# A change to a kernel

A Trainium2 kernel in raw Bass. Each change is traced through the code before it is run; then its result is given, and at the end why.

## The inputs

From the reference program:

~~~python
kernel_name = 'mk_pixart_resid_d2_seqx_r8_7ea5da'
~~~

The reference program's inputs, by name, type and shape:

~~~text
x: float32 [2, 512, 128]
cond_1024: float32 [2, 128]
ctx_1024: float32 [2, 77, 128]
mask_BxS_bf0: bool [2, 512]
mask_BxS2_bf0: bool [2, 77]
L0_xcond_attn1_wq: float32 [128, 1024]
L0_xcond_attn1_wk: float32 [128, 1024]
L0_xcond_attn1_wv: float32 [128, 1024]
L0_xcond_attn1_wo: float32 [1024, 128]
L0_xcond_attn1_bo: float32 [128]
L0_xcond_attn2_wq: float32 [128, 1024]
L0_xcond_attn2_wk: float32 [128, 1024]
L0_xcond_attn2_wv: float32 [128, 1024]
L0_xcond_attn2_wo: float32 [1024, 128]
L0_xcond_attn2_bo: float32 [128]
L0_xcond_ff_w1: float32 [128, 1024]
L0_xcond_ff_b1: float32 [1024]
L0_xcond_ff_w2: float32 [512, 128]
L0_xcond_ff_b2: float32 [128]
L0_xcond_norm1_w: float32 [128, 256]
L0_xcond_norm1_b: float32 [256]
L0_xcond_norm2_w: float32 [128, 256]
L0_xcond_norm2_b: float32 [256]
L0_xcond_norm3_w: float32 [128, 256]
L0_xcond_norm3_b: float32 [256]
L0_ffn_positions: int32 [128]
L0_ffn_theta: float32 [32]
L0_ffn_gamma1: float32 [128]
L0_ffn_gamma2: float32 [128]
L0_ffn_q_w: float32 [128, 1024]
L0_ffn_q_b: float32 [1024]
L0_ffn_k_w: float32 [128, 1024]
L0_ffn_k_b: float32 [1024]
L0_ffn_v_w: float32 [128, 1024]
L0_ffn_v_b: float32 [1024]
L0_ffn_o_w: float32 [1024, 128]
L0_ffn_o_b: float32 [128]
L0_ffn_router_w: float32 [128, 31]
L0_ffn_router_b: float32 [31]
L0_ffn_sh_w1: float32 [128, 128]
L0_ffn_sh_b1: float32 [128]
L0_ffn_sh_w2: float32 [128, 128]
L0_ffn_sh_b2: float32 [128]
L0_ffn_re_w1: float32 [31, 128, 128]
L0_ffn_re_b1: float32 [31, 128]
L0_ffn_re_w2: float32 [31, 128, 128]
L0_ffn_re_b2: float32 [31, 128]
L1_xcond_n1_w: float32 [6, 256, 128]
L1_xcond_n1_b: float32 [6, 256]
L1_xcond_n2_w: float32 [6, 256, 128]
L1_xcond_n2_b: float32 [6, 256]
L1_xcond_n3_w: float32 [6, 256, 128]
L1_xcond_n3_b: float32 [6, 256]
L1_xcond_qkv_w: float32 [6, 384, 128]
L1_xcond_so_w: float32 [6, 128, 128]
L1_xcond_cq_w: float32 [6, 128, 128]
L1_xcond_ck_w: float32 [6, 128, 128]
L1_xcond_cv_w: float32 [6, 128, 128]
L1_xcond_co_w: float32 [6, 128, 128]
L1_xcond_f1_w: float32 [6, 512, 128]
L1_xcond_f1_b: float32 [6, 512]
L1_xcond_f2_w: float32 [6, 128, 512]
L1_xcond_f2_b: float32 [6, 128]
L1_ffn_gate_w: float32 [64, 128]
L1_ffn_gate_bias: float32 [64]
L1_ffn_We_gate: float32 [64, 128, 64]
L1_ffn_We_up: float32 [64, 128, 64]
L1_ffn_We_down: float32 [64, 64, 128]
L1_ffn_Ws_gate: float32 [128, 64]
L1_ffn_Ws_up: float32 [128, 64]
L1_ffn_Ws_down: float32 [64, 128]
~~~

## The kernel

This version passes the check below. Parts that the changes do not touch are left out, as marked.

~~~python
from contextlib import ExitStack
import numpy as np
import concourse.bass as bass
from concourse import mybir
ALU = mybir.AluOpType
ACT = mybir.ActivationFunctionType
AX = mybir.AxisListType
F32 = mybir.dt.float32
BF16 = mybir.dt.bfloat16
I32 = mybir.dt.int32
U8 = mybir.dt.uint8
P = 128
B = 2
S = 512
TB = S // P
T = B * TB
CTX = 77
H = 16
DH = 64
PAIRS = H // 2
LAYERS = 6
HD = 8
# ... lines 23 to 29 stand in the diff
E_R = 31
EW = 2 * P + 1
TOPK_PAD = 40
E_D = 64
F_D = 64
G_D = 8
PAIR_D = E_D // 2
class Chain:
    def __init__(self, eng, sem):
        self.eng, self.sem, self.base, self.n = eng, sem, 0, 0
    def step(self, ins):
        ins.then_inc(self.sem, 1)
        self.n += 1
        return ins
    def after(self, ins):
        self.step(ins)
        self.eng.wait_ge(self.sem, self.base + self.n)
# ... lines 47 to 53 left out
def rstd_steps(c, dve, m, n, rms):
# ... lines 55 to 57 left out
    for _ in range(3):
# ... lines 59 to 73 left out
    for _ in range(3):
# ... lines 75 to 78 left out
def norm_steps(c, dve, m, src, dst, n, rms=False, row=None, apart=None):
    if apart:
        dve.sem_inc(apart, 1)
# ... lines 82 to 84 left out
    if apart:
        dve.sem_inc(apart, 1)
# ... lines 87 to 97 left out
    for bank in banks:
# ... lines 99 to 102 left out
def build(nc, a, debug=None):
    ctx = ExitStack()
    with ctx:
        def sb(name, shape, dt=F32):
            return ctx.enter_context(nc.sbuf_tensor(name, shape, dt))
        taken = []
        def sem(name):
            taken.append(nc.alloc_semaphore(name=name))
            return taken[-1]
# ... lines 112 to 116 left out
        m.sb, m.sem = sb, sem
        m.x = sb("x", [P, T, P])
        m.y = sb("y", [P, T, P])
        m.xn = sb("xn", [P, T, P])
        m.hT = sb("hT", [P, B, S])
        m.st = sb("st", [P, T, 6])
        m.mv = sb("mv", [P, T, 2])
        m.lnv = sb("lnv", [P, T])
        m.lnt = sb("lnt", [P, T])
        m.lnu = sb("lnu", [P, T])
        m.rs = sb("rs", [P, T])
# ... lines 128 to 135 left out
        m.ps = ctx.enter_context(nc.psum_tensor("ps", [P, 8, 512], F32))
        m.big = sb("big", [P, E_MOE * EW])
        m.pair = sb("pair", [P, 4 * S])
        m.cn = sb("cn", [P, T * P])
# ... lines 140 to 144 left out
        e.gates = m.cn[:, 0:T * E_MOE].rearrange("p (t e) -> p t e", e=E_MOE)
        e.b2 = m.cn[0:E_MOE, T * E_MOE:T * E_MOE + P]
        e.rw, e.rb = sb("rw", [P, E_R]), sb("rb", [P, E_R])
        with nc.sbuf_tensor("B_cos", [P, S], F32) as m.cos, nc.sbuf_tensor("B_sin", [P, S], F32) as m.sin, \
# ... lines 149 to 155 stand in the diff
                return finish(nc, a, m)
            stage_b(nc, a, m, e)
        next_stage()
        if debug == "B":
# ... lines 160 to 163 left out
def finish(nc, a, m):
    stored = m.sem("stored")
    with nc.Block() as block:
        @block.sync
        def _(sp):
            sp.dma_start(a["out"].rearrange("(t p) d -> p t d", p=P), m.x[:]).then_inc(stored, 16)
            sp.wait_ge(stored, 16)
# ... lines 171 to 181 left out
class Opening:
    def __init__(self, m, a, loads):
        self.m, self.a, self.loads = m, a, loads
        self.tables_loaded, self.x_loaded, self.cond_loaded, self.rows_loaded, self.ctx_loaded, self.ident_set, \
            self.ident_made, self.emb_done, self.order, self.aff_ready, self.reduced, self.zeroed, \
            self.masked, self.row_order = \
            (m.sem("start_" + s) for s in ("tables_loaded", "x_loaded", "cond_loaded", "rows_loaded", "ctx_loaded",
                                           "ident_set", "ident_made", "emb_done", "order", "aff_ready", "reduced",
                                           "zeroed", "masked", "row_order"))
        self.angle_chain = Chain(None, self.reduced)
        self.inner = [Norm(m, f"A0n{b}", b, src=m.x, dst=m.y) for b in range(B)]
# ... lines 193 to 197 left out
    def sync(self, sp):
# ... lines 199 to 203 left out
        sp.dma_start(m.theta[:], a["theta"]).then_inc(self.tables_loaded, 16)
# ... lines 205 to 240 left out
    def vector(self, dve):
# ... lines 242 to 253 left out
        dve.sem_inc(self.aff_ready, 1)
# ... lines 255 to 299 left out
def norm_block(nc, m, name, k=None, first=None, add_row=None, rms_row=None, to_y=False,
               first_only=False, loads=None, later=None):
    order = m.sem(name + "_order")
    xn_ready, turned, hT_ready = m.sem(name + "_xn"), m.sem(name + "_turned"), m.sem(name + "_hT")
    emb_done, tables = m.sem(name + "_emb"), m.sem(name + "_tables")
    with nc.Block() as block:
# ... lines 306 to 308 left out
        def _(dve):
            c = Chain(dve, order)
            if first:
                norm_steps(c, dve, m, lambda t: m.x[:, t, :], lambda t: m.y[:, t, :], T)
            row = None if rms_row is None else m.rows[:, rms_row, :]
            source = m.x if first_only else m.y
            norm_steps(c, dve, m, lambda t: source[:, t, :], lambda t: m.xn[:, t, :], T, rms_row is not None, row)
            dve.sem_inc(xn_ready, 1)
            if later is not None:
                dve.wait_ge(emb_done, 1)
                set_affine(c, dve, m, m.normb, 3, 18)
            if to_y:
                c.after(dve.tensor_copy(m.y[:], m.xn[:]))
            if add_row is not None:
                c.after(dve.tensor_tensor(m.y[:], m.y[:],
                                          m.rows[:, add_row:add_row + 1, :].broadcast_to([P, T, P]), ALU.add))
        @block.tensor
        def _(pe):
            if later is not None:
                embed(pe, m, later, 18, emb_done)
            pe.wait_ge(xn_ready, 1)
            for b in range(B):
                for t in range(TB):
                    last = pe.transpose(m.ps[:, b, t * P:(t + 1) * P], m.xn[:, b * TB + t, :], m.ident[:])
                last.then_inc(turned, 1)
        @block.scalar
        def _(act):
            if later is not None:
                act.activation(m.sin[:], m.sin[:], ACT.Sin).then_inc(tables, 1)
                act.activation(m.cos[:], m.cos[:], ACT.Sin).then_inc(tables, 1)
                act.wait_ge(tables, 2)
                act.activation(m.sin[:], m.sin[:], ACT.Copy, scale=m.theta[:, 1:2]).then_inc(tables, 1)
                act.activation(m.cosq, m.cos[:], ACT.Copy, scale=0.125).then_inc(tables, 1)
                act.wait_ge(tables, 4)
                act.activation(m.sinq, m.sin[:], ACT.Copy, scale=0.125).then_inc(tables, 1)
            for b in range(B):
                act.wait_ge(turned, b + 1)
                if k is None:
                    act.activation(m.hT[:, b, :], m.ps[:, b, :], ACT.Copy).then_inc(hT_ready, 1)
                else:
                    act.activation(m.hT[:, b, :], m.ps[:, b, :], ACT.Identity, bias=m.aff[:, k, 1, b:b + 1],
                                   scale=m.aff[:, k, 0, b:b + 1]).then_inc(hT_ready, 1)
class Norm:
    def __init__(self, m, name, b, k=None, rms_row=None, add_row=None, src=None, dst=None):
        self.m, self.b, self.k, self.rms_row, self.add_row = m, b, k, rms_row, add_row
        self.src, self.dst = m.y if src is None else src, m.xn if dst is None else dst
        self.order, self.xn_ready, self.turned, self.hT_ready = \
            (m.sem(f"{name}_{s}") for s in ("order", "xn_ready", "turned", "hT_ready"))
# ... lines 357 to 366 left out
    def root(self, dve, part):
        m, c = self.m, self.c
        if part == 0:
            seed_steps(c, dve, m, TB, self.rms_row is not None)
# ... lines 371 to 375 left out
    def apply(self, dve):
        m, b, c = self.m, self.b, self.c
        for t in range(TB):
            k = b * TB + t
            if self.rms_row is not None:
                ins = dve.scalar_tensor_tensor(self.dst[:, k, :], self.src[:, k, :], m.rs[:, t:t + 1], m.rows[:, self.rms_row, :],
                                               ALU.mult, ALU.mult)
            else:
                ins = dve.tensor_scalar(self.dst[:, k, :], self.src[:, k, :], m.mv[:, t, 0:1], m.rs[:, t:t + 1],
                                        ALU.subtract, ALU.mult)
            c.after(ins) if t == TB - 1 else c.step(ins)
        dve.sem_inc(self.xn_ready, 1)
        if self.add_row is not None:
# ... lines 389 to 396 left out
    def copy(self, act, source):
        m, b, k = self.m, self.b, self.k
        if k is None:
            return act.activation(m.hT[:, b, :], source, ACT.Copy)
        return act.activation(m.hT[:, b, :], source, ACT.Identity, bias=m.aff[:, k, 1, b:b + 1],
                              scale=m.aff[:, k, 0, b:b + 1])
# ... lines 403 to 409 stand in the diff
    ring = Mem()
# ... lines 411 to 417 stand in the diff
    S_BANK, PV_BANK, RING = 0, 6, (4, 5, 7)
    keys = lambda t: (t + 1) * P if causal else S
# ... lines 420 to 428 stand in the diff
            return [(("p", i, 0), (0, 1))]
        return [(("p", i, 0), (0,)), (("p", i, 1), (1,))]
    def arrived(eng, key):
        bank, use = place[key]
        eng.wait_ge(filled[bank], use)
        return bank
    def drained(eng, key):
        bank, use = place[key]
        eng.wait_ge(emptied[bank], use)
    ring.arrived, ring.drained = arrived, drained
    with nc.sbuf_tensor(name + "_q", [P, 3, S], F32) as qT, \
            nc.sbuf_tensor(name + "_k", [P, 3, S], F32) as kT, \
            nc.sbuf_tensor(name + "_rot", [P, 2, 2, S], F32) as rot, \
            nc.sbuf_tensor(name + "_v", [P, 4, TB, P], F32) as v, \
            nc.sbuf_tensor(name + "_nm", [P, 2, 2], F32) as nm, \
            nc.sbuf_tensor(name + "_sums", [P, 2, 2], F32) as sums, \
            nc.sbuf_tensor(name + "_inv", [P, 2, 2], F32) as inv, \
            nc.sbuf_tensor(name + "_p", [P, 2, 2, S], F32) as prob, \
            nc.sbuf_tensor(name + "_pT", [P, 2, TB, 2, S], F32) as probT, \
            nc.sbuf_tensor(name + "_cT", [P, 2, S], F32) as cT, nc.Block() as block:
        if opening is not None:
            opening.memory(rot[:].rearrange("p i r s -> p (i r s)"))
            block.sync(opening.sync)
        if opening is not None or rope is not None:
            @block.gpsimd
            def _(pool):
                if opening is not None:
                    opening.gpsimd(pool)
                    opening.masks(pool)
# ... lines 458 to 468 stand in the diff
            weight = lambda n, col: w[:, n % PAIRS, col:col + P]
            uses, turns, begun = dict.fromkeys(RING, 0), [], []
            def fill(key):
                bank = RING[len(turns) % len(RING)]
# ... lines 473 to 479 left out
            def project(n, what):
                if n not in begun:
                    begun.append(n)
                    for (first, _), loaded in zip(W_PARTS, w_loaded):
                        if first == n:
                            pe.wait_ge(loaded, 16)
                    if n == PAIRS and opening is not None:
                        drained(pe, "turn_norm")
                bank = fill((what, n))
                if what == "v":
                    for t in range(TB):
                        last = pe.matmul(ps[:, bank, t * P:(t + 1) * P], lhsT=hT(n)[:, t * P:(t + 1) * P],
                                         rhs=weight(n, WV), start=True, stop=True)
                else:
                    last = pe.matmul(ps[:, bank, :], lhsT=weight(n, column[what]), rhs=hT(n), start=True, stop=True)
                last.then_inc(filled[bank], 1)
            def scores(i):
                n, t = divmod(i, TB)
                if t == 0:
                    if rope is None:
                        drained(pe, ("q", n))
                        drained(pe, ("k", n))
                    else:
                        pe.wait_ge(q_ready, n + 1)
                        pe.wait_ge(k_ready, n + 1)
# ... lines 505 to 507 left out
                for h in range(2):
                    last = pe.matmul(ps[:, first + h, 0:keys(t)], lhsT=qT[half(h), n % 3, t * P:(t + 1) * P],
                                     rhs=kT[half(h), n % 3, 0:keys(t)], start=True, stop=not causal)
                if causal:
# ... lines 512 to 514 left out
                last.then_inc(s_done, 1)
            def turn(i):
                n, t = divmod(i, TB)
                pe.wait_ge(p_ready, 2 * (i + 1))
                for key, heads in turned(i):
                    bank = fill(key)
                    for j, h in enumerate(heads):
# ... lines 522 to 526 left out
            def weigh(n, kt):
                if kt == 0:
                    drained(pe, ("v", n))
                    for t in (TB - 2, TB - 1):
                        for key, _ in turned(n * TB + t):
# ... lines 532 to 535 left out
                for h in range(2):
                    last = pe.matmul(ps[half(h), PV_BANK, q0:S], lhsT=v[:, n % 4, kt, half(h)],
                                     rhs=probT[:, n % 2, kt, h, q0:S], start=kt == 0, stop=kt == TB - 1)
                last.then_inc(pv_done, 1)
            def project_out(n):
                pe.wait_ge(cT_ready, n + 1)
                bank = fill(("out", n))
                for t in range(TB):
                    last = pe.matmul(ps[:, bank, t * P:(t + 1) * P], lhsT=cT[:, n % 2, t * P:(t + 1) * P],
                                     rhs=weight(n, WO), start=True, stop=True)
# ... lines 546 to 557 stand in the diff
                if i + 2 < STEPS:
                    scores(i + 2)
# ... lines 560 to 568 stand in the diff
                    bank = fill("turn_norm")
                    opening.outer[1].turn(pe, ps[:, bank, :]).then_inc(filled[bank], 1)
                if tail is not None:
                    tail.tensor(pe, n, t, ring)
            project_out(N - 2)
            for kt in range(TB):
                weigh(N - 1, kt)
            project_out(N - 1)
        @block.scalar
        def _(act):
            def copy_v(n):
                bank = arrived(act, ("v", n))
                if n >= 4:
# ... lines 582 to 587 stand in the diff
                if i >= 2:
                    for key, _ in turned(i - 2):
                        arrived(act, key)
                for h in range(2):
                    act.activation(prob[:, i % 2, h, 0:keys(t)], ps[:, S_BANK + 2 * (i % 2) + h, 0:keys(t)], ACT.Exp,
                                   bias=nm[:, i % 2, h:h + 1], accum_out=sums[:, i % 2, h:h + 1]).then_inc(exp_done, 1)
            def copy_turned(i):
                n, t = divmod(i, TB)
# ... lines 596 to 603 left out
            def copy_context(n):
# ... lines 605 to 607 left out
                if rope is None:
                    ins = act.activation(cT[:, n % 2, :], ps[:, PV_BANK, :], ACT.Copy)
                else:
                    ins = act.activation(cT[:, n % 2, :], ps[:, PV_BANK, :], ACT.Identity,
                                         bias=bias[:, n % PAIRS, BIAS_V:BIAS_V + 1])
# ... lines 613 to 626 stand in the diff
                if i + 2 < STEPS:
                    exps(i + 2)
                if opening is not None and (n, t) == (PAIRS - 4, 3):
                    bank = arrived(act, "turn_norm")
                    opening.outer[1].copy(act, ps[:, bank, :]).then_inc(emptied[bank], 1)
                if tail is not None:
                    tail.scalar(act, n, t, ring)
            copy_context(N - 2)
            copy_context(N - 1)
        @block.vector
        def _(dve):
            c = Chain(dve, inverted)
            if opening is not None:
                opening.vector(dve)
            def copy_qk(n, i):
                bank = arrived(dve, ("qk"[i], n))
                if n >= 3:
                    dve.wait_ge(s_done, (n - 2) * TB)
                if i == 0:
                    ins = dve.tensor_scalar(qT[:, n % 3, :], ps[:, bank, :], SCALE, None, ALU.mult)
# ... lines 647 to 665 stand in the diff
                dve.wait_ge(s_done, i + 1)
                dve.tensor_reduce(nm[:, i % 2, :], ps[:, first:first + 2, 0:keys(t)], AX.X, ALU.max, negate=True)\
                    .then_inc(max_done, 1)
            def weights(i):
                n, t = divmod(i, TB)
# ... lines 671 to 675 left out
            def add_out(n):
                bank = arrived(dve, ("out", n))
                if n % PAIRS:
                    drained(dve, ("out", n - 1))
                b = n // PAIRS
# ... lines 681 to 698 stand in the diff
                    weights(i + 1)
                if t == 0 and n >= 3:
                    add_out(n - 3)
                    if n - 3 == PAIRS - 1 and tail is not None:
                        drained(dve, ("out", PAIRS - 1))
                if opening is not None:
# ... lines 705 to 707 left out
                if tail is not None:
                    tail.vector(dve, n, t, ring)
            for n in range(N - 3, N):
                add_out(n)
def cross_attention_block(nc, m, name, w, w_loaded, out, head, tail):
    sem = lambda s: m.sem(f"{name}_{s}")
    ones_zeroed, consts_set = sem("ones_zeroed"), sem("consts_set")
    kp_done, vp_done, k_ready, v_ready = sem("kp_done"), sem("vp_done"), sem("k_ready"), sem("v_ready")
    q_done, q_ready, s_done, max_done, split_order = \
        (sem(s) for s in ("q_done", "q_ready", "s_done", "max_done", "split_order"))
    nm_ready, nm_turned, nmT_ready = sem("nm_ready"), sem("nm_turned"), sem("nmT_ready")
    st_done, exp_done, den_done, pv_done, inverted, cn_ready = \
        (sem(s) for s in ("st_done", "exp_done", "den_done", "pv_done", "inverted", "cn_ready"))
    out_done, oT_ready, o_turned, y_added = sem("out_done"), sem("oT_ready"), sem("o_turned"), sem("y_added")
    TAIL_ADDED = 1
    WQ, WK, WV, WO = (P * i for i in range(4))
    N = B * PAIRS
    SCALE = 0.125
    S_BANK, ST_BANK, PV_BANK, DEN_BANK, OUT_BANK, MISC = 0, 2, 4, 5, 6, 7
    CONSTS = 4
    half = lambda h: slice(DH * h, DH * (h + 1))
    ps = m.ps
    with nc.sbuf_tensor(name + "_q", [P, 3, S], F32) as qT, \
            nc.sbuf_tensor(name + "_k", [P, PAIRS, B, CTX], F32) as kT, \
            nc.sbuf_tensor(name + "_v", [CTX, B, PAIRS, P], F32) as v, \
            nc.sbuf_tensor(name + "_nm", [P, 2, 2, TB], F32) as nm, \
            nc.sbuf_tensor(name + "_nmp", [P, TB, P], BF16) as nmp, \
            nc.sbuf_tensor(name + "_nmT", [P, 2, S], BF16) as nmT, \
            nc.sbuf_tensor(name + "_ones2", [P, CTX], BF16) as ones2, \
            nc.sbuf_tensor(name + "_ones", [P, DH], F32) as ones, \
            nc.sbuf_tensor(name + "_p", [CTX, 2, 2, S], F32) as prob, \
            nc.sbuf_tensor(name + "_den", [P, S], F32) as den, \
            nc.sbuf_tensor(name + "_cn", [P, 2, S], F32) as cn, \
            nc.sbuf_tensor(name + "_oT", [P, S], F32) as oT, nc.Block() as block:
        @block.gpsimd
        def _(pool):
            pool.memset(ones2[:], 0.0).then_inc(ones_zeroed, 1)
            pool.memset(nmp[:], 0.0).then_inc(consts_set, 1)
            pool.memset(ones[:], 1.0).then_inc(consts_set, 1)
            pool.wait_ge(ones_zeroed, 1)
            pool.wait_ge(consts_set, 2)
            for h in range(2):
                pool.memset(ones2[DH * h:DH * h + 2, :], 1.0).then_inc(consts_set, 1)
                pool.wait_ge(consts_set, 3 + h)
        @block.tensor
        def _(pe):
            weight = lambda n, col: w[:, n % PAIRS, col:col + P]
            def queries(n):
                if n == 0:
                    pe.wait_ge(v_ready, 2 * B)
                elif n == 1:
                    pe.wait_ge(q_ready, 1)
# ... lines 760 to 763 left out
            def scores(n):
                b, p = divmod(n, PAIRS)
                pe.wait_ge(q_ready, n + 1)
# ... lines 767 to 773 left out
                last.then_inc(s_done, 1)
            def turn_max(n):
                pe.wait_ge(nm_ready, n + 1)
                pe.wait_ge(q_ready, min(n + 2, N))
# ... lines 778 to 822 left out
            for p in range(PAIRS):
                if p in (2, 4, 6):
                    pe.wait_ge(k_ready, p // 2)
# ... lines 826 to 829 left out
            for b in range(B):
                for q in range(2):
                    pe.matmul(ps[0:CTX, 4 + 2 * b + q, :], lhsT=m.ctxT[:, b, :],
                              rhs=w[:, 4 * q:4 * q + 4, WV:WV + P], start=True, stop=True).then_inc(vp_done, 1)
# ... lines 834 to 836 left out
            pe.wait_ge(k_ready, PAIRS // 2)
# ... lines 838 to 856 left out
            pe.wait_ge(max_done, N)
# ... lines 858 to 862 left out
        def _(act):
            def copy_q(n):
                act.wait_ge(q_done, n + 1)
                act.activation(qT[:, n % 3, :], ps[:, MISC, :], ACT.Copy).then_inc(q_ready, 1)
            def copy_max(n):
                act.wait_ge(nm_turned, n + 1)
                act.activation(nmT[:, n % 2, :], ps[:, MISC, 0:S // 2].bitcast(BF16), ACT.Copy).then_inc(nmT_ready, 1)
            def exps(n):
                act.wait_ge(st_done, n + 1)
                if n >= 2:
                    act.wait_ge(pv_done, n - 1)
                act.activation(prob[:, n % 2, :, :], ps[0:CTX, ST_BANK:ST_BANK + 2, :], ACT.Exp, scale=SCALE)\
                    .then_inc(exp_done, 1)
            def copy_out(b):
                act.wait_ge(out_done, (b + 1) * PAIRS)
                act.activation((oT, out)[b][:], ps[:, OUT_BANK, :], ACT.Copy).then_inc(oT_ready, 1)
            for b in range(B):
                for q in range(2):
                    act.wait_ge(vp_done, 2 * b + q + 1)
                    act.activation(v[:, b, 4 * q:4 * q + 4, :],
                                   ps[0:CTX, 4 + 2 * b + q, :].rearrange("p (k d) -> p k d", d=P), ACT.Copy)\
                        .then_inc(v_ready, 1)
            copy_q(0)
            copy_q(1)
            copy_max(0)
            for u in range(N):
                if u + 2 < N:
                    copy_q(u + 2)
                exps(u)
                if u + 1 < N:
                    copy_max(u + 1)
                if u == 2:
                    act.wait_ge(head.turned, 1)
                    head.copy(act, ps[:, OUT_BANK, :]).then_inc(head.hT_ready, 1)
                if u == PAIRS + 1:
                    copy_out(0)
            act.wait_ge(tail.turned, 1)
            tail.copy(act, ps[:, S_BANK, :]).then_inc(tail.hT_ready, 1)
            copy_out(1)
        @block.vector
        def _(dve):
            c = Chain(dve, split_order)
            def row_max(n):
                dve.wait_ge(s_done, n + 1)
# ... lines 907 to 931 left out
            for i in range(PAIRS // 2):
                dve.wait_ge(kp_done, i + 1)
                dve.tensor_copy(kT[:, 2 * i:2 * i + 2, :, :], ps[:, i % 2, 0:2 * B * CTX]
                                .rearrange("p (k b c) -> p k b c", k=2, b=B)).then_inc(k_ready, 1)
# ... lines 936 to 966 left out
def stage_a(nc, a, m):
    w1_loaded = [m.sem(f"A1_w_loaded{i}") for i in range(3)]
    w2_loaded = [m.sem(f"A2_w_loaded{i}") for i in range(3)]
    later_loaded = m.sem("later_loaded")
    C4 = 4
    sem = lambda s: m.sem("A3_" + s)
    loaded, g_done, a_done, gelu_done, u_ready, f_done, y_added = \
        (sem(s) for s in ("loaded", "g_done", "a_done", "gelu_done", "u_ready", "f_done", "y_added"))
    norm2 = [Norm(m, f"A2n{b}", b, k=1, add_row=R_BO2) for b in range(B)]
    norm3 = [Norm(m, f"A3n{b}", b, k=2, add_row=R_FB2) for b in range(B)]
    with nc.sbuf_tensor("A_out", [P, S], F32) as out, nc.sbuf_tensor("A3_w1", [P, 8 * P], F32) as w1, nc.sbuf_tensor("A3_b1", [P, 8], F32) as b1, \
            nc.sbuf_tensor("A3_w2", [P, C4, P], F32) as w2:
        with nc.sbuf_tensor("A1_w", [P, PAIRS, 4 * P], F32) as w_self, \
                nc.sbuf_tensor("A2_w", [P, PAIRS, 4 * P], F32) as w_cross:
            def loads(sp):
# ... lines 982 to 987 left out
                sp.dma_start(m.bias[:], a["B_bias"]).then_inc(later_loaded, 16)
# ... lines 989 to 1014 left out
def feed_forward_a(nc, m, w1, b1, w2, loaded, g_done, a_done, gelu_done, u_ready, f_done, y_added, later_loaded,
                   out, head):
    C4 = 4
    o_turned, out_added = m.sem("A3_o_turned"), m.sem("A3_out_added")
    with nc.sbuf_tensor("A3_g", [P, 2, S], F32) as g, nc.sbuf_tensor("A3_u", [P, B, C4, S], F32) as u, \
            nc.Block() as block:
        @block.sync
        def _(sp):
            sp.wait_ge(later_loaded, 32)
        @block.tensor
        def _(pe):
            for t in range(TB):
                last = pe.transpose(m.ps[:, 6, t * P:(t + 1) * P], out[:, t * P:(t + 1) * P], m.ident[:])
            last.then_inc(o_turned, 1)
            pe.wait_ge(loaded, 48)
            for b in range(B):
                if b:
                    pe.wait_ge(head.hT_ready, 1)
                for i in range(C4):
                    n = b * C4 + i
                    if n >= 2:
                        pe.wait_ge(gelu_done, n - 1)
                    pe.matmul(m.ps[:, n % 2, :], lhsT=w1[:, (C4 + i) * P:(C4 + i + 1) * P], rhs=m.hT[:, b, :],
                              start=True, stop=True).then_inc(g_done, 1)
                    if n >= 2:
                        pe.wait_ge(u_ready, n - 1)
                    pe.matmul(m.ps[:, 2 + n % 2, :], lhsT=w1[:, i * P:(i + 1) * P], rhs=m.hT[:, b, :],
                              start=True, stop=True).then_inc(a_done, 1)
                if b == 0:
                    head.turn(pe, m.ps[:, 7, :]).then_inc(head.turned, 1)
                for t in range(TB):
                    for i in range(C4):
                        if t == 0:
                            pe.wait_ge(u_ready, b * C4 + i + 1)
                        last = pe.matmul(m.ps[:, 4 + b, t * P:(t + 1) * P], lhsT=u[:, b, i, t * P:(t + 1) * P],
                                         rhs=w2[:, i, :], start=i == 0, stop=i == C4 - 1)
                last.then_inc(f_done, 1)
        @block.scalar
        def _(act):
            act.wait_ge(loaded, 48)
            for n in range(B * C4):
                act.wait_ge(g_done, n + 1)
                if n >= 2:
                    act.wait_ge(u_ready, n - 1)
                act.activation(g[:, n % 2, :], m.ps[:, n % 2, :], ACT.Gelu,
                               bias=b1[:, C4 + n % C4:C4 + n % C4 + 1]).then_inc(gelu_done, 1)
                if n == C4 - 1:
                    act.wait_ge(head.turned, 1)
                    head.copy(act, m.ps[:, 7, :]).then_inc(head.hT_ready, 1)
        @block.vector
        def _(dve):
            dve.wait_ge(o_turned, 1)
            y = m.y[:, TB:2 * TB, :]
            dve.tensor_tensor(y, y, m.ps[:, 6, :].rearrange("p (t d) -> p t d", t=TB), ALU.add).then_inc(out_added, 1)
            dve.wait_ge(out_added, 1)
            head.begin(dve)
            head.stats(dve)
            dve.wait_ge(loaded, 48)
            for b in range(B):
                for i in range(C4):
                    n = b * C4 + i
                    dve.wait_ge(gelu_done, n + 1)
                    dve.wait_ge(a_done, n + 1)
                    dve.scalar_tensor_tensor(u[:, b, i, :], m.ps[:, 2 + n % 2, :], b1[:, i:i + 1], g[:, n % 2, :],
                                             ALU.add, ALU.mult).then_inc(u_ready, 1)
                    if n < 2:
                        head.root(dve, 2 * n)
                        head.root(dve, 2 * n + 1)
                    if n == 2:
                        head.apply(dve)
            c = Chain(dve, y_added)
            for b in range(B):
                dve.wait_ge(f_done, b + 1)
                y, x = m.y[:, b * TB:(b + 1) * TB, :], m.x[:, b * TB:(b + 1) * TB, :]
                c.after(dve.tensor_tensor(y, y, m.ps[:, 4 + b, :].rearrange("p (t d) -> p t d", t=TB), ALU.add))
                c.after(dve.tensor_tensor(x, x, y, ALU.add))
B_CHUNK = 4
def stage_b(nc, a, m, e):
    w_loaded = m.sem("B_w_loaded")
    wa_loaded = [m.sem(f"B1_w_loaded{i}") for i in range(3)]
    def loads(sp):
        load_pairs(sp, wa, a["B_w"], wa_loaded)
        for i in range(E_MOE // B_CHUNK):
            part = slice(i * B_CHUNK, (i + 1) * B_CHUNK)
            sp.dma_start(e.w[:, part, :], a["B_ew"][part].rearrange("e p c -> p e c")).then_inc(w_loaded, 16)
# ... lines 1100 to 1106 stand in the diff
        tail = batch0_tail(m, e, Router(m, "B3", e, small, 0), w_loaded)
        self_attention_block(nc, m, "B1", wa, wa_loaded, rope=((m.cosq, m.sinq), (m.cos[:], m.sin[:])), bias=m.bias, tail=tail)
EXPERT_LOADS = E_MOE // B_CHUNK + 3
ROUTER_SMALL = TB * (E_R + 1 + 2 * TOPK_PAD + 8 + 1)
class Router(Norm):
    def __init__(self, m, name, e, small, b):
        super().__init__(m, name, b, rms_row=R_G2)
        self.e = e
        self.logits_done, self.l_ready, self.e_done, self.gates_ready, self.g_turned, self.gT_ready = \
            (m.sem(f"{name}_{s}") for s in ("logits_done", "l_ready", "e_done", "gates_ready", "g_turned", "gT_ready"))
# ... lines 1117 to 1163 left out
def batch0_tail(m, e, r, w_loaded):
    tail = Mem()
    ps = m.ps
# ... lines 1167 to 1184 left out
    def vector(dve, u, kt, ring):
# ... lines 1186 to 1193 left out
        if (u, kt) == (PAIRS + 5, 2):
# ... lines 1195 to 1197 left out
            dve.sem_inc(ring.emptied[bank], 1)
# ... lines 1199 to 1450 left out
        for half in range(2):
# ... lines 1452 to 1530 left out
def stage_c(nc, a, m, e_b):
    with ExitStack() as held:
# ... lines 1533 to 1539 left out
        cross.validc, cross.bias = sb("validc", [CTX, B]), sb("biasx", [CTX, B])
# ... lines 1541 to 1549 left out
        rot = first[:, 0:4 * S].rearrange("p (i k s) -> p i k s", i=2, k=2)
# ... lines 1551 to 1583 left out
        ps = m.ps
        SCALE = 1.0 / float(np.sqrt(np.float32(HD)))
        S_BANK, ST_BANK, PV_BANK, RING = 0, 2, 4, (5, 6, 7)
        (const_loaded, consts_made, consts_set, rows_ready, rows_stacked, w_loaded0, w_loaded1, filled0, filled1,
# ... lines 1588 to 1592 left out
         bias_added, seeded, cross_loaded, kc_ready, sel_made) = \
            (m.sem("C_" + n) for n in
# ... lines 1595 to 1602 left out
        (d_small, d_w_loaded0, d_w_loaded1, dn_ready, d_order, w_ready, gT_ready, sel_set, dsel_made, gate_done, up_done,
         wb_done, silu_done, mid_done, h_ready, down_done, acc_ready) = \
            (m.sem("D_" + n) for n in
# ... lines 1606 to 1608 left out
        y_added = m.sem("C_y_added")
# ... lines 1610 to 1615 left out
        emptied = {0: emptied0, 1: emptied1, 2: emptied2, 3: emptied3, 4: emptied4, 5: emptied5, 6: emptied6, 7: emptied7}
        place = {}
        def arrived(eng, key):
            bank, use = place[key]
            eng.wait_ge(filled[bank], use)
            return bank
        def drained(eng, key):
            bank, use = place[key]
            eng.wait_ge(emptied[bank], use)
# ... lines 1625 to 1635 left out
        with nc.Block() as block:
            @block.tensor
            def _(pe):
                uses, turns = dict.fromkeys(filled, 0), []
                def take(key, bank):
                    uses[bank] += 1
                    place[key] = bank, uses[bank]
                    if uses[bank] > 1:
                        pe.wait_ge(emptied[bank], uses[bank] - 1)
                    return bank
# ... lines 1646 to 1726 left out
                def project(key, n, norm, col):
                    drained(pe, norm)
                    bank = fill(key)
                    pe.matmul(ps[:, bank, :], lhsT=weight(n, col), rhs=hT[:], start=True, stop=True)\
                        .then_inc(filled[bank], 1)
# ... lines 1732 to 1887 left out
                def enter(b, e):
# ... lines 1889 to 1908 left out
                    if e:
# ... lines 1910 to 1915 left out
                        half, pair = divmod(e - 1, PAIR_D // 2)
# ... lines 1917 to 1988 left out
            def _(sp):
# ... lines 1990 to 1997 left out
                def stack(n, i, part):
                    dst = (qs, ks)[i]
                    for r, combo in enumerate(COMBOS):
                        if combo[i] == part:
                            sp.dma_start(dst[r:P:8, n % B, :, :], parts[:, i, part, :]).then_inc(stacked, 16)
# ... lines 2003 to 2068 left out
            def _(pool):
# ... lines 2070 to 2075 left out
                def step(n, s):
                    b, at = n % B, GPSIMD[n % B]
                    if s in at["ADD_K"]:
                        for r in range(2):
                            drained(pool, ("k", n, r))
                        pool.tensor_tensor(full[:, 1, :], rot[:, 1, 0, :], rot[:, 1, 1, :], ALU.add).then_inc(k_sum, 1)
# ... lines 2082 to 2110 left out
                def spread_gates():
# ... lines 2112 to 2114 left out
                    for part in range(3):
                        for half in range(2):
# ... lines 2117 to 2120 left out
                            pool.wait_ge(dsel_made, 2 * part + half + 1)
# ... lines 2122 to 2128 left out
            def _(act):
# ... lines 2130 to 2159 left out
                def step(n, s):
# ... lines 2161 to 2205 left out
                    for q in hits(at["EXP_X"], s):
# ... lines 2207 to 2210 left out
                        for r in range(4):
                            bank = arrived(act, ("stx", n, q, r))
                            act.activation(probx[:, q % 2, r, :], ps[0:CTX, bank, :], ACT.Exp,
                                           bias=cross.bias[:, b:b + 1], scale=SCALE).then_inc(emptied[bank], 1)
# ... lines 2215 to 2221 left out
                    for i in hits(at["GELU"], s):
                        bank = arrived(act, ("ff", n, i))
                        act.activation(u[:, i, :], ps[:, bank, :], ACT.Gelu,
                                       bias=w[:, layer(n) % 2, LB1 + i:LB1 + i + 1]).then_inc(emptied[bank], 1)
# ... lines 2226 to 2233 left out
                def expert(k):
# ... lines 2235 to 2237 left out
                    act.activation(e_b.h[:, k % 2, :], ps[:, bank, :], ACT.Gelu,
                                   bias=e_b.w[:, k % E_MOE, 2 * P:2 * P + 1]).then_inc(emptied[bank], 1)
# ... lines 2240 to 2275 left out
            def _(dve):
# ... lines 2277 to 2328 left out
                def step(n, s):
# ... lines 2330 to 2348 left out
                    if s in at["ADD_Q"]:
                        for r in range(2):
                            drained(dve, ("q", n, r))
                        dve.tensor_tensor(full[:, 0, :], rot[:, 0, 0, :], rot[:, 0, 1, :], ALU.add).then_inc(q_sum, 1)
# ... lines 2353 to 2525 left out
                def consts(i):
                    if i == 0:
# ... lines 2528 to 2532 left out
                        dve.sem_inc(rows_ready, 1)
# ... lines 2534 to 2537 left out
                    else:
# ... lines 2539 to 2545 left out
                        if i == CONST_PARTS - 1:
                            dve.sem_inc(consts_made, CONSTS_MADE)
                def apart(name, b, e):
# ... lines 2549 to 2558 left out
                    elif name == "shift_b":
                        bank = arrived(dve, ("logits_b", b))
                        rt.shift(dve, ps[:, bank, :])
                        dve.sem_inc(emptied[bank], 1)
# ... lines 2563 to 2582 left out
                    elif name == "norm":
# ... lines 2584 to 2588 left out
                        dve.sem_inc(dn_ready, 1)
# ... lines 2590 to 2595 left out
                    elif name == "step":
# ... lines 2597 to 2602 left out
                        if e == 0:
# ... lines 2604 to 2606 left out
                            dve.sem_inc(h_ready, 1)
# ... lines 2608 to 2623 left out
                for late, what in merged(VECTOR, early_plan["DVE"] + plan["DVE"]):
                    if late:
                        apart(*what)
                    else:
                        step(*what)
                for b in range(B):
                    drained(dve, ("da", b))
def kernel(**inputs):
# ... lines 2632 to 2641 left out
    return r.results[0]["out"].reshape(B, S, P)
def lay_out(i):
    cat, stack = np.concatenate, np.stack
    out = {"x": i["x"].reshape(B * S, P), "condT": i["cond_1024"].T,
           "ctxT": i["ctx_1024"].transpose(2, 0, 1)}
    a, c = "L0_xcond_", "L1_xcond_"
    nw = [i[f"{a}norm{k}_w"] for k in (1, 2, 3)] + [i[f"{c}n{k}_w"][l].T for l in range(LAYERS) for k in (1, 2, 3)]
    nb = [i[f"{a}norm{k}_b"] for k in (1, 2, 3)] + [i[f"{c}n{k}_b"][l] for l in range(LAYERS) for k in (1, 2, 3)]
    out["norm_w"] = cat(nw, 1)
    out["norm_b"] = stack(nb).reshape(21, 2, P).transpose(2, 0, 1)
    f = "L0_ffn_"
    out["rows"] = cat([stack([i[a + "attn1_bo"], i[a + "attn2_bo"], i[a + "ff_b2"], i[f + "o_b"],
                              i[f + "gamma1"], i[f + "gamma2"]]), i[c + "f2_b"]])
    def pairs(o, *projections):
        cols = lambda x: x.reshape(P, PAIRS, P)
        first = [cols(x) for x in projections]
        return cat(first[:3] + [o.reshape(PAIRS, P, P).transpose(1, 0, 2)] + first[3:], 2)
    for n, s in (("A1_w", "attn1_"), ("A2_w", "attn2_")):
        q, k, v, o = (i[a + s + x] for x in ("wq", "wk", "wv", "wo"))
        out[n] = pairs(o, q, k, v)
# ... lines 2662 to 2678 stand in the diff
    w2 = cat([i[f + "re_w2"], i[f + "sh_w2"][None]])
    b1 = cat([i[f + "re_b1"], i[f + "sh_b1"][None]])
    out["B_ew"] = cat([w1, w2, b1[:, :, None]], 2)
    out["B_b2"] = cat([i[f + "re_b2"], i[f + "sh_b2"][None]])
    row = np.arange(P)
# ... lines 2684 to 2690 left out
    for l in range(LAYERS):
        q, k, v = i[c + "qkv_w"][l].reshape(3, P, P)
        so, cq, ck, cv, co = (i[c + n + "_w"][l] for n in ("so", "cq", "ck", "cv", "co"))
        layers.append(cat([q[place].T, q[turned].T, k[place].T, k[turned].T, v.T, so.T, cq[placex].T, cq[turnedx].T,
                           co.T, i[c + "f1_w"][l].T,
                           i[c + "f2_w"][l].T.reshape(4, P, P).transpose(1, 0, 2).reshape(P, 4 * P),
                           i[c + "f1_b"][l].reshape(4, P).T], 1))
        cross.append(cat([ck[placex].T, ck[turnedx].T, cv.T], 1))
    out["C_w"] = stack(layers)
    out["C_wx"] = stack(cross, 1)
    out["C_slot"] = (row[:, None] % 32 // HD == np.arange(4)).astype(np.float32)
    inv = (1.0 / np.float32(10000.0) ** (np.arange(HD // 2, dtype=np.float32) / np.float32(HD // 2)))
    angle = np.arange(S, dtype=np.float32)[:, None] * inv.astype(np.float32)
    for name, d in (("", dim), ("x", dimx)):
        side = np.where(d < HD // 2, np.float32(-1), np.float32(1))
        out["C_cos" + name] = np.cos(angle).T[d % (HD // 2)]
        out["C_sin" + name] = np.sin(angle).T[d % (HD // 2)] * side[:, None]
    ms, mc = i["mask_BxS_bf0"], i["mask_BxS2_bf0"]
    out["mask_rows"], out["maskc_rows"] = ms, mc
    out["mask_cols"] = ms.reshape(B, TB, P).transpose(2, 0, 1)
    out["maskc_cols"] = mc.T
    d = "L1_ffn_"
    out["D_gw"], out["D_gb"] = i[d + "gate_w"].T, i[d + "gate_bias"]
    side_by_side = lambda w: w.reshape(PAIR_D, 2, P, F_D).transpose(0, 2, 1, 3).reshape(PAIR_D, P, P)
    out["D_ew"] = stack([side_by_side(i[d + "We_gate"]), side_by_side(i[d + "We_up"]),
                         i[d + "We_down"].reshape(PAIR_D, P, P)], 2)
    wide = lambda w: cat([w, w], 1)
    down = i[d + "Ws_down"]
    out["D_ws"] = stack([wide(i[d + "Ws_gate"]), wide(i[d + "Ws_up"]), cat([down, down], 0)], 1)
    return {n: np.ascontiguousarray(x) for n, x in out.items()}
~~~

## The check

Each version is built for the chip and then run in the instruction-level simulator with its race detector on. The run must end, and the outputs must be finite and agree with the reference within bounds. A version can fail by a data race, a semaphore race, a deadlock, NaN or inf, wrong values, a read of memory that it has not written, or a refusal by the build. The simulator fills memory that was never written with NaN and refuses most reads of bytes that still belong to an earlier tile.

## Change 1, to the kernel above

~~~diff
--- before.py
+++ after.py
@@ -23,7 +23,7 @@
 EPS = 1e-5
 NEG = -1.0e30
 RSQRT_MAGIC = 0x5F3759DF
-BIAS_V = 4
+BIAS_Q, BIAS_K, BIAS_V = range(3)
 R_BO1, R_BO2, R_FB2, R_OB, R_G1, R_G2, R_F2B = range(7)
 ROWS = 6 + LAYERS
 E_MOE = 32
@@ -149,7 +149,7 @@
                 nc.sbuf_tensor("B_theta", [P, 2], F32) as m.theta, \
                 nc.sbuf_tensor("maskq", [P, P], BF16) as m.maskq, nc.sbuf_tensor("maskk", [P, P], BF16) as m.maskk, \
                 nc.sbuf_tensor("normw_later", [P, 18 * 2 * P], F32) as m.normw_later, \
-                nc.sbuf_tensor("B1_bias", [P, PAIRS, 5], F32) as m.bias:
+                nc.sbuf_tensor("B1_bias", [P, PAIRS, 3], F32) as m.bias:
             stage_a(nc, a, m)
             next_stage()
             if debug == "A":
@@ -403,7 +403,9 @@
 def self_attention_block(nc, m, name, w, w_loaded, rope=None, bias=None, tail=None, opening=None):
     causal = rope is not None
     sem = lambda s: m.sem(f"{name}_{s}")
-    roped, q_ready, k_ready = sem("roped"), sem("q_ready"), sem("k_ready")
+    raw_ready, cos_done, sin_done, q_ready, k_ready = \
+        (sem(s) for s in ("raw_ready", "cos_done", "sin_done", "q_ready", "k_ready"))
+    swapped = [sem("q_swapped"), sem("k_swapped")]
     s_done, max_done, exp_done, inverted, p_ready = \
         (sem(s) for s in ("s_done", "max_done", "exp_done", "inverted", "p_ready"))
     pv_done, cT_ready = sem("pv_done"), sem("cT_ready")
@@ -411,7 +413,7 @@
     ring.filled = {bank: sem(f"filled{bank}") for bank in (4, 5, 7)}
     ring.emptied = {bank: sem(f"emptied{bank}") for bank in (4, 5, 7)}
     filled, emptied, place = ring.filled, ring.emptied, {}
-    WQ, WK, WV, WO, WQR, WKR = (P * i for i in range(6))
+    WQ, WK, WV, WO = (P * i for i in range(4))
     N = B * PAIRS
     STEPS = N * TB
     SCALE = 0.125
@@ -420,9 +422,7 @@
     first_q = lambda kt: kt * P if causal else 0
     half = lambda h: slice(DH * h, DH * (h + 1))
     ps = m.ps
-    pieces = ("q", "qr", "k", "kr") if causal else ("q", "k")
-    column = {"q": WQ, "qr": WQR, "k": WK, "kr": WKR}
-    at_step = (("q", "qr"), ("k", "kr"), ("v",), ()) if causal else (("q",), ("k",), ("v",), ())
+    column = {"q": WQ, "k": WK}
     def turned(i):
         n, t = divmod(i, TB)
         if 2 * keys(t) <= S:
@@ -458,11 +458,23 @@
                 if rope is not None:
                     for n in range(N):
                         for i, (dst, ready) in enumerate(((qT, q_ready), (kT, k_ready))):
-                            pool.wait_ge(roped, n * 4 + 2 * i + 2)
-                            if n >= 3:
-                                pool.wait_ge(s_done, (n - 2) * TB)
-                            pool.tensor_tensor(dst[:, n % 3, :], rot[:, i, 0, :], rot[:, i, 1, :], ALU.add)\
+                            turned_rows = rot[:, i, 1, :]
+                            pool.wait_ge(swapped[i], 32 * (n + 1))
+                            pool.tensor_tensor(turned_rows, turned_rows, rope[i][1], ALU.mult).then_inc(sin_done, 1)
+                            pool.wait_ge(sin_done, 2 * n + i + 1)
+                            pool.wait_ge(cos_done, 2 * n + i + 1)
+                            pool.tensor_tensor(dst[:, n % 3, :], dst[:, n % 3, :], turned_rows, ALU.add)\
                                 .then_inc(ready, 1)
+        if rope is not None:
+            @block.sync
+            def _(sp):
+                for n in range(N):
+                    for i, ready in enumerate((q_ready, k_ready)):
+                        sp.wait_ge(raw_ready, 2 * n + i + 1)
+                        if n:
+                            sp.wait_ge(ready, n)
+                        for r in range(2):
+                            sp.dma_start(rot[r:P:2, i, 1, :], rot[1 - r:P:2, i, 0, :]).then_inc(swapped[i], 16)
         @block.tensor
         def _(pe):
             hT = lambda n: m.hT[:, n // PAIRS, :]
@@ -546,12 +558,12 @@
                 last.then_inc(filled[bank], 1)
             if opening is not None:
                 opening.tensor(pe, ps[:, S_BANK, :])
-            for what in pieces:
+            for what in "qk":
                 project(0, what)
             for i in range(2):
                 scores(i)
                 project(i, "v")
-            for what in pieces:
+            for what in "qk":
                 project(1, what)
             for i in range(STEPS):
                 n, t = divmod(i, TB)
@@ -560,9 +572,8 @@
                 turn(i)
                 if n:
                     weigh(n - 1, t)
-                if n + 2 < N:
-                    for what in at_step[t]:
-                        project(n + 2, what)
+                if n + 2 < N and t < 3:
+                    project(n + 2, "qkv"[t])
                 if t == TB - 1 and n >= 2:
                     project_out(n - 2)
                 if opening is not None and (n, t) == (PAIRS - 4, 3):
@@ -582,6 +593,15 @@
                     act.wait_ge(pv_done, (n - 3) * TB)
                 act.activation(v[:, n % 4, :, :], ps[:, bank, :].rearrange("p (t d) -> p t d", d=P), ACT.Copy)\
                     .then_inc(emptied[bank], 1)
+            def copy_raw(n, i):
+                bank = arrived(act, ("qk"[i], n))
+                if n:
+                    act.wait_ge(swapped[i], 32 * n)
+                    act.wait_ge(cos_done, 2 * n + i - 1)
+                act.activation(rot[:, i, 0, :], ps[:, bank, :], ACT.Identity,
+                               bias=bias[:, n % PAIRS, BIAS_Q + i:BIAS_Q + i + 1]).then_inc(emptied[bank], 1)
+                drained(act, ("qk"[i], n))
+                act.sem_inc(raw_ready, 1)
             def exps(i):
                 n, t = divmod(i, TB)
                 act.wait_ge(max_done, i + 1)
@@ -613,14 +633,22 @@
                 ins.then_inc(cT_ready, 1)
             if opening is not None:
                 opening.scalar(act, ps[:, S_BANK, :])
+            if rope is not None:
+                copy_raw(0, 0)
+                copy_raw(0, 1)
             exps(0)
             copy_v(0)
             exps(1)
             copy_v(1)
+            if rope is not None:
+                copy_raw(1, 0)
+                copy_raw(1, 1)
             for i in range(STEPS):
                 n, t = divmod(i, TB)
                 if t == 0 and n >= 2:
                     copy_context(n - 2)
+                if rope is not None and t in (1, 2) and n + 2 < N:
+                    copy_raw(n + 2, t - 1)
                 copy_turned(i)
                 if t == 2 and n + 2 < N:
                     copy_v(n + 2)
@@ -647,19 +675,16 @@
                 else:
                     ins = dve.tensor_copy(kT[:, n % 3, :], ps[:, bank, :])
                 ins.then_inc(emptied[bank], 1)
-            def rotate(n, i, r):
-                bank = arrived(dve, (pieces[2 * i + r], n))
-                if n and r == 0:
-                    dve.wait_ge((q_ready, k_ready)[i], n)
-                dve.scalar_tensor_tensor(rot[:, i, r, :], ps[:, bank, :], bias[:, n % PAIRS, 2 * i + r:2 * i + r + 1],
-                                         rope[i][r], ALU.add, ALU.mult).then_inc(emptied[bank], 1)
-                drained(dve, (pieces[2 * i + r], n))
-                dve.sem_inc(roped, 1)
-            def take(n, what):
+            def rotate(n, i):
+                dve.wait_ge(raw_ready, 2 * n + i + 1)
+                if n >= 3:
+                    dve.wait_ge(s_done, (n - 2) * TB)
+                dve.tensor_tensor((qT, kT)[i][:, n % 3, :], rot[:, i, 0, :], rope[i][0], ALU.mult).then_inc(cos_done, 1)
+            def take(n, i):
                 if rope is None:
-                    copy_qk(n, "qk".index(what))
+                    copy_qk(n, i)
                 else:
-                    rotate(n, *divmod(pieces.index(what), 2))
+                    rotate(n, i)
             def row_max(i):
                 n, t = divmod(i, TB)
                 first = S_BANK + 2 * (i % 2)
@@ -681,18 +706,17 @@
                 y = m.y[:, b * TB:(b + 1) * TB, :]
                 dve.tensor_tensor(y, y, ps[:, bank, :].rearrange("p (t d) -> p t d", t=TB), ALU.add)\
                     .then_inc(emptied[bank], 1)
-            for what in pieces:
-                take(0, what)
+            for i in range(2):
+                take(0, i)
             row_max(0)
             row_max(1)
             weights(0)
-            for what in pieces:
-                take(1, what)
+            for i in range(2):
+                take(1, i)
             for i in range(STEPS):
                 n, t = divmod(i, TB)
                 if n + 2 < N and t in (1, 2):
-                    for what in at_step[t - 1]:
-                        take(n + 2, what)
+                    take(n + 2, t - 1)
                 if i + 2 < STEPS:
                     row_max(i + 2)
                 if i + 1 < STEPS:
@@ -1100,7 +1124,7 @@
         sp.dma_start(e.b2, a["B_b2"]).then_inc(w_loaded, 16)
         sp.dma_start(e.rw[:], a["B_rw"]).then_inc(w_loaded, 16)
         sp.dma_start(e.rb[:], a["B_rb"].rearrange("(o e) -> o e", o=1).broadcast_to([P, E_R])).then_inc(w_loaded, 16)
-    with nc.sbuf_tensor("B1_w", [P, PAIRS, 6 * P], F32) as wa, \
+    with nc.sbuf_tensor("B1_w", [P, PAIRS, 4 * P], F32) as wa, \
             nc.sbuf_tensor("B3_small", [P, ROUTER_SMALL], F32) as small:
         norm_block(nc, m, "B0n", first=True, rms_row=R_G1, to_y=True, add_row=R_OB, loads=loads,
                    later=m.normw_later)
@@ -2662,17 +2686,11 @@
     out["A_w1"] = i[a + "ff_w1"]
     out["A_b1"] = i[a + "ff_b1"].reshape(8, P).T
     out["A_w2"] = i[a + "ff_w2"].reshape(4, P, P).transpose(1, 0, 2)
-    even_odd = np.arange(DH).reshape(DH // 2, 2).T.reshape(-1)
-    order = (np.arange(H)[:, None] * DH + even_odd).reshape(-1)
-    swap = (np.arange(H)[:, None] * DH + np.roll(even_odd, DH // 2)).reshape(-1)
     q, k, v, o = (i[f + x] for x in ("q_w", "k_w", "v_w", "o_w"))
-    bq, bk, bv = (i[f + x] for x in ("q_b", "k_b", "v_b"))
-    bias = stack([bq[order], bq[swap], bk[order], bk[swap], bv], 1).reshape(PAIRS, P, 5)
-    out["B_bias"] = bias.transpose(1, 0, 2)
-    out["B_w"] = pairs(o, q[:, order], k[:, order], v, q[:, swap], k[:, swap])
-    half = DH // 2
-    sign = np.tile(np.repeat(np.array([-1.0, 1.0], np.float32), half), 2)
-    out["theta"] = stack([np.tile(i[f + "theta"], 4), sign], 1)
+    out["B_bias"] = stack([i[f + x] for x in ("q_b", "k_b", "v_b")], 1).reshape(PAIRS, P, 3).transpose(1, 0, 2)
+    out["B_w"] = pairs(o, q, k, v)
+    sign = np.tile(np.array([-1.0, 1.0], np.float32), DH)
+    out["theta"] = stack([np.tile(np.repeat(i[f + "theta"], 2), 2), sign], 1)
     out["positions"] = np.arange(S, dtype=np.float32)
     out["B_rw"], out["B_rb"] = i[f + "router_w"], i[f + "router_b"]
     w1 = cat([i[f + "re_w1"], i[f + "sh_w1"][None]])
~~~

### Trace

1. Hunks in order.
   - Constants: `BIAS_Q, BIAS_K, BIAS_V` become 0, 1, 2.
   - `B1_bias` shrinks from 5 to 3 columns.
   - Semaphores: `roped` goes; `raw_ready`, `cos_done`, `sin_done` and two `swapped` come.
   - `WQR`, `WKR`, `pieces` and `at_step` go.
   - Pool: multiplies `rot[:, i, 1, :]` by the sine table, then adds it into `qT`/`kT`.
   - A new sync body swaps odd and even partitions of `rot` by DMA.
   - PE: projects q, k, v at t = 0, 1, 2 on ring banks 4, 5, 7.
   - ScalarE: `copy_raw`, placed before `exps(0)`, after `copy_v(1)`, and at t = 1, 2.
   - VectorE: `rotate` becomes one cosine product into `qT`/`kT`.
   - `B1_w` shrinks to 4*P columns.
   - Host layout: natural q/k order, with theta and sign interleaved.

2. Layout. Is the rotation still the same? `q_b`, `k_b`, `v_b` stacked on axis 1 give (1024, 3), reshaped to (8, 128, 3) and transposed to (128, 8, 3), which matches `m.bias`. `pairs(o, q, k, v)` gives 3 + 1 blocks of 128, so 512 columns in the order WQ, WK, WV, WO. `np.repeat(theta, 2)` is 64 long, tiled twice to 128. `sign` is [-1, 1] tiled 64 times, also 128. Partition 2j gets raw[2j]·cos − raw[2j+1]·sin, and partition 2j+1 gets raw[2j+1]·cos + raw[2j]·sin. The old even rows had sign −1 and their partner was the odd row, so this is the same rotation. The bias is added by `copy_raw` before the swap, so the swapped row carries its own bias. The 0.125 sits in both `m.cosq` and `m.sinq`. Scores sum over the 64 rows of a head, and q and k change order together. Values close.

3. Swap DMA. `rot[r:P:2, i, 1, :]` from `rot[1 - r:P:2, i, 0, :]`: r = 0 writes 0, 2, ..., 126 from 1, 3, ..., 127, and r = 1 the reverse. Each moves 64 partitions of 2048 contiguous bytes. Only dim 0 steps partitions, which is the form that the Trainium skill's page on DMA allows. Source plane 0 and destination plane 1 are disjoint, and the two destinations are disjoint too, so their order is irrelevant. There is no cast, so the sync queue is legal.

4. Shared count of two DMAs. Can `swapped[i]` reach a value with part of the data missing? That page warns that two transfers in flight on one semaphore can meet an intermediate threshold early. The waits are `32 * (n + 1)` on Pool and `32 * n` on ScalarE, never 16. Could transfers of n+1 help meet 32(n+1)? They are issued after `sp.wait_ge(ready, n + 1)`, and that increment follows Pool's own wait on 32(n+1). For ScalarE, transfers of n need `raw_ready` 2n+i+1, which is incremented after its wait on 32n. Every wait sees only complete sums. The last value is 32·16 = 512.

5. Other counts. `cos_done` is incremented only by VectorE in the order (0,q), (0,k), (1,q), ..., so (n, i) makes 2n+i+1. `copy_raw(n, i)` waits 2n+i−1 = 2(n−1)+i+1, the cosine of (n−1, i). For n = 1, i = 0 it is 1, and for n = 15, i = 1 it is 30, both right. `raw_ready` follows `drained(act, ...)`, so it is no bare issue-order signal: the increment comes after the wait on the activation's own completion. `sin_done` is incremented by Pool alone, also 2n+i+1.

6. Plane 0 of `rot`. Writer: ScalarE for n. Earlier readers: the DMAs of n−1, covered by `act.wait_ge(swapped[i], 32 * n)`, and the VectorE product, covered by the `cos_done` wait. New readers, the sync queue and VectorE, both wait for `raw_ready` 2n+i+1. First read at n = 0: ScalarE writes all 128 rows first. Closed.

7. Plane 1. Writers: DMA, then Pool in place. The DMA of n waits for `ready` ≥ n, the completed add of n−1, which is the last reader. Pool's product waits for both transfers. Between the in-place product and the add stands `pool.wait_ge(sin_done, 2 * n + i + 1)`, so no Pool result is read without a wait. The sine table was made before this block and is SBUF, because `m.ps` covers all eight PSUM banks; Pool may read it.

8. `qT`/`kT` slots. VectorE now writes slot n % 3. For n = 3 it waits `s_done` ≥ 4, the four score steps of pair 0; for n = 15 it waits 52, through pair 12. PE had passed `q_ready` and `k_ready` for that pair, so the older Pool add is also complete. Pool adds in place after `cos_done`, and PE reads after `q_ready`/`k_ready` n+1. All operands start at partition 0, so the hang rule for two SBUF inputs in different quadrants does not apply.

9. Start-up on the ring. Fills: q0→4, k0→5, v0→7, v1→4, q1→5, k1→7, first turned→4. q0 and k0 are emptied by `copy_raw(0, 0)` and `copy_raw(0, 1)` before ScalarE waits on any maximum. VectorE makes the cosines, Pool and sync finish, PE does scores(0), and `row_max(0)` frees `exps(0)`. Then v0 is copied, scores(1) runs, `exps(1)` and the v1 copy follow. q1 needs bank 5's first emptying, done; k1 needs v0 emptied, done by `copy_v(0)`. `weights(0)` precedes `take(1, 0)` but needs only `exps(0)`. No cycle.

10. Middle trip, n = 5. Causal steps turn 1, 1, 2, 2 banks. The attention fills are T0, q7, T1, k7, T2a, T2b, v7, T3a, T3b, out3. Could ScalarE, now emptying q and k, block itself? Its order is T0; q7, T1; k7, T2a, T2b, v7; T3a, T3b, the same as the fills. q7 is projected at t = 0 and copied at t = 1. T2a needs q7's bank, emptied at t = 1; v7 needs k7's, emptied first thing at t = 2. T1 needs out2's bank, emptied by VectorE at t = 0.

11. Cross waits at that trip. VectorE at (5,1) waits for `raw_ready` 15. ScalarE reaches it after `exps` of step 22, whose maximum VectorE made at (5,0). VectorE's `s_done` wait is 20, scores through step 19, issued long before. ScalarE waits for `cos_done` 13, from `take(6, 0)` at (4,1), and `swapped[0]` 224, the swap of pair 6, which needs the add of pair 5. PE wants `q_ready` 8 at (6,2), after all of this. Closed.

12. Last trips. At n = 13, t = 1, 2, q and k of pair 15 are copied; for n = 14, 15 all engines skip by `n + 2 < N`. Sync and Pool loop 16 times, matching 32 `raw_ready` increments. PE waits for the last adds through scores(60).

13. The tail. It also fills ring banks, and its PE lines are left out, so the exact rotation there cannot be formed. The printed part gets `ring` and increments `ring.emptied[bank]`, so banks are looked up. The new `copy_raw` waits for a projection from PE's preceding iteration, ahead of that iteration's tail call, which shows no new cycle.

14. Block bodies. The new sync body exists only with `rope`, the other only with `opening`; the printed calls never pass both. The block gains four semaphores net. `wa` loses 8192 bytes per partition and nothing grows. `bias` reads on ScalarE use columns 0 to 2 of 3.

15. Weighing. No fault is found. The riskiest access is the partition-swap DMA over `rot`. It is closed by `sp.wait_ge(ready, n)` for its destination and by `act.wait_ge(swapped[i], 32 * n)` for its source. The remaining doubt is the unprinted tail on the shorter ring sequence. The forecast is a pass.

Verdict before the run: it passes the check (chance of passing: 88 in 100).

### Result

The version passed the check. It also gave the right result on a Trainium2 chip.

## Why change 1 passed

A near version failed with a semaphore race:

~~~text
SemaphoreRace: Pool (I-4481) waits for semaphore $121 B1_swapped >= 32, which can be met by SP (I-4643) (incremented it to 16), SP (I-4644) (incremented it to 32) and also by SP (I-4646) (incremented it to 48), SP (I-4647) (incremented it to 64): on hardware the wait may pass after either.
~~~

From that version to this one:

~~~diff
--- before.py
+++ after.py
@@ -404,6 +404,7 @@
     causal = rope is not None
     sem = lambda s: m.sem(f"{name}_{s}")
-    raw_ready, swapped, cos_done, sin_done, q_ready, k_ready = \
-        (sem(s) for s in ("raw_ready", "swapped", "cos_done", "sin_done", "q_ready", "k_ready"))
+    raw_ready, cos_done, sin_done, q_ready, k_ready = \
+        (sem(s) for s in ("raw_ready", "cos_done", "sin_done", "q_ready", "k_ready"))
+    swapped = [sem("q_swapped"), sem("k_swapped")]
     s_done, max_done, exp_done, inverted, p_ready = \
         (sem(s) for s in ("s_done", "max_done", "exp_done", "inverted", "p_ready"))
@@ -459,5 +460,5 @@
                         for i, (dst, ready) in enumerate(((qT, q_ready), (kT, k_ready))):
                             turned_rows = rot[:, i, 1, :]
-                            pool.wait_ge(swapped, 32 * (2 * n + i + 1))
+                            pool.wait_ge(swapped[i], 32 * (n + 1))
                             pool.tensor_tensor(turned_rows, turned_rows, rope[i][1], ALU.mult).then_inc(sin_done, 1)
                             pool.wait_ge(sin_done, 2 * n + i + 1)
@@ -474,5 +475,5 @@
                             sp.wait_ge(ready, n)
                         for r in range(2):
-                            sp.dma_start(rot[r:P:2, i, 1, :], rot[1 - r:P:2, i, 0, :]).then_inc(swapped, 16)
+                            sp.dma_start(rot[r:P:2, i, 1, :], rot[1 - r:P:2, i, 0, :]).then_inc(swapped[i], 16)
         @block.tensor
         def _(pe):
@@ -596,5 +597,5 @@
                 bank = arrived(act, ("qk"[i], n))
                 if n:
-                    act.wait_ge(swapped, 32 * (2 * n + i - 1))
+                    act.wait_ge(swapped[i], 32 * n)
                     act.wait_ge(cos_done, 2 * n + i - 1)
                 act.activation(rot[:, i, 0, :], ps[:, bank, :], ACT.Identity,
~~~

The easiest place to break was the completion count of the swap DMAs. SP issues two transfers for q, then two for k, and it does not wait for q's to land.

In the near version all four increment one `swapped`. Pool's first wait there, `32 * (2 * n + i + 1)`, is 32. The message names four SP instructions: I-4643 and I-4644 take the count to 16 and 32, and I-4646 and I-4647 take it to 48 and 64. They are likely q's pair and k's pair for n = 0. K's increments can stand in for q's, so Pool could multiply rows that have not landed.

This version uses `swapped = [sem("q_swapped"), sem("k_swapped")]` with `pool.wait_ge(swapped[i], 32 * (n + 1))`. Within one semaphore the next pair is held by `sp.wait_ge(ready, n)`. That count follows Pool's add, hence Pool's own wait. ScalarE's wait for `32 * n` precedes the `raw_ready` increment that releases the transfers of n. Only two transfers can therefore be in flight on a semaphore, and each wait asks for both in full.

The rule comes from the message and from the Trainium skill's page on DMA: transfers in flight that share a semaphore can meet a wait meant for one of them.

The trace in hindsight. Step 4 decided it. It asked whether another transfer could help meet the Pool and ScalarE waits, and closed both with `sp.wait_ge(ready, n)` and the order around `raw_ready`. Recounted: the final `swapped[i]` is 32·16 = 512; at n = 5 the waits 15, 20, 13 and 224 of step 11 hold; four semaphores net and 8192 bytes in step 14 hold. Step 13 rested on left-out lines of the tail; the pass settles for the simulator that it adds no deadlock with the new ring sequence, and the chip run gave the right result too.

To carry over. When a change puts DMAs for two buffers on one queue, check for each completion wait whether a later transfer on the same semaphore can be in flight before that wait is met. Separate semaphores per buffer help only if the next transfer on each is also ordered after the wait or after the increments that the wait counts.
